# A change to a kernel

A Trainium2 kernel in raw Bass. Each change is traced through the code before it is run; then its result is given, and at the end why.

## The inputs

The reference program's inputs, by name, type and shape:

~~~text
L0_attn_x: float32 [1, 4096, 256]
L0_attn_ln_gamma: float32 [256]
L0_attn_ln_beta: float32 [256]
L0_attn_W_up: float32 [256, 256]
L0_attn_b_up: float32 [256]
L0_attn_conv_w: float32 [128, 1, 3]
L0_attn_conv_b: float32 [128]
L0_attn_W_delta: float32 [128, 128]
L0_attn_b_delta: float32 [128]
L0_attn_W_B: float32 [128, 64]
L0_attn_W_C: float32 [128, 64]
L0_attn_A_log: float32 [128, 64]
L0_attn_D: float32 [128]
L0_attn_W_down: float32 [128, 256]
L0_attn_b_down: float32 [256]
L0_ffn_gate: float32 [256, 8]
L0_ffn_experts_w1: float32 [8, 256, 1024]
L0_ffn_experts_w2: float32 [8, 1024, 256]
L0_ffn_experts_w3: float32 [8, 256, 1024]
~~~

## The kernel

This version passes the check below. Parts that the changes do not touch are left out, as marked.

~~~python
from contextlib import ExitStack
import numpy as np
import concourse.bass as bass
from concourse import mybir
P = 128
T, D, E, I, N = 4096, 256, 8, 1024, 64
NT = T // P
CH = 512
NC = T // CH
TC = CH // P
PAIRS = P // 2
QUADS = PAIRS // 4
PAIR_COUNT = NC * PAIRS
SLOT = 256
# ... lines 15 to 23 left out
H_RING, P_RING, B_RING, D_RING = 8, 8, 2, 4
SETS = 4
YH_RING = 6
EPS = 1e-5
F32, F32R, I32, U32 = mybir.dt.float32, mybir.dt.float32r, mybir.dt.int32, mybir.dt.uint32
ALU, ACT, AX = mybir.AluOpType, mybir.ActivationFunctionType, mybir.AxisListType
# ... lines 30 to 40 stand in the diff
        for k in range(KS):
            if k == TR and i + 1 < TILES:
                turns.append(("rows", i + 1, 0))
            turns.append(("step", i, k))
    return turns
def turns_by_pair():
    experts, done, by_pair = expert_turns(), 0, []
    live = LIVE_TILES * (KS + 1)
    for s in range(PAIR_COUNT):
        c, at, here = s // PAIRS, s % PAIRS, []
        if at in PRODUCT_AT and c + 1 < NC:
            here.append((PRODUCT_AT[at], c + 1, 0))
        elif at in DOWN_AT and c > 0:
# ... lines 54 to 76 left out
TURNS = [t for here in BY_PAIR for t in here]
NUMBER = {t: i for i, t in enumerate(TURNS)}
def work_at(s):
    c, at, here = s // PAIRS + 1, s % PAIRS, []
    if c < NC:
        for name, first in WORK_AT.items():
            if 0 <= at - first < WORK_PARTS.get(name, 1):
                here.append((name, c, at - first))
    return here
def mamba_and_experts(nc, x, gam, bet, w_up, b_up, conv_w, conv_b, w_dl, b_dl, w_b2, w_c2, a_log,
                      dvec, w_dn, b_dn, gate, w_all, c_ident, c_upper, c_pick, c_win, c_first,
                      c_start, c_token, out):
    with ExitStack() as ctx:
        def sb(name, shape, dt=F32):
            return ctx.enter_context(nc.sbuf_tensor(name, shape, dt))
        def sem(name):
            return ctx.enter_context(nc.semaphore(name))
        x_sorted = nc.dram_tensor("x_sorted", [TILES * SLOT, ROW], F32).ap()
        results = nc.dram_tensor("results", [2 * T + PADS * P, D], F32).ap()
# ... lines 96 to 102 stand in the diff
        spare = sb("spare", [P, 7, CH])
        wring = sb("wring", [P, KS, WROW])
# ... lines 105 to 111 stand in the diff
        goal = sb("goal", [P, TILES, SH, 2])
        xgT = sb("xgT", [P, 2, 2, SLOT])
        o_sb = sb("o_sb", [P, SH, D])
        th = sb("th", [P, SLOT])
        gt = sb("gt", [P, 2, SLOT])
        ue = sb("ue", [P, 2, SLOT])
        hid = sb("hid", [P, 4, SLOT])
        ident = sb("ident", [P, P])
# ... lines 120 to 123 left out
        vec = sb("vec", [P, 12])
        half = sb("half", [P, 5])
# ... lines 126 to 131 left out
        new_i = sb("new_i", [P, TILES], I32)
        live_i = sb("live_i", [P, TILES], I32)
        wup = hid[:, 0:2, :]
        upper, cpick = hid[:, 2, 0:P], hid[:, 2, P:P + 32]
        ones, first, start, token = (hid[:, 3, a:b] for a, b in ((0, P), (P, P + E), (P + E, P + E + TILES),
                                                                 (P + E + TILES, P + E + TILES + NT)))
# ... lines 138 to 148 stand in the diff
        pad_rows = arena[:, 0:PADS * ROW].rearrange("p (v c) -> p v c", c=ROW)
        stat = ring[:, 14, 0:6 * NT].rearrange("p (n k) -> p n k", k=6)
        mv = ring[:, 14, 192:192 + 2 * NT].rearrange("p (n k) -> p n k", k=2)
        rs, ve, root, ve2, root2 = (ring[:, 14, 256 + NT * k:256 + NT * (k + 1)] for k in range(5))
# ... lines 153 to 159 stand in the diff
            return rep[:, :, :].rearrange("p c t -> p (c t)")[:, c * (CH + 2) + at:c * (CH + 2) + at + CH]
        def cols(c):
            return slice(c * CH, (c + 1) * CH)
        def rows_of(slot):
            return ring[:, slot:slot + 2, :].rearrange("p a t -> p (a t)").rearrange("p (n c) -> p n c", c=D)
        OUT_AT, TANH_AT = (4 * SETS + 2, 4 * SETS + 4), (4 * SETS, 4 * SETS + 6)
        x_again = [a.rearrange("p (n c) -> p n c", c=D) for k in range(3) for a in (
            b_rep[:, 2 * k * CH:2 * (k + 1) * CH],
            c_rep[:, :, :].rearrange("p c t -> p (c t)")[:, 2 * k * CH:2 * (k + 1) * CH],
            spare[:, 2 * k:2 * k + 2, :].rearrange("p a t -> p (a t)"))]
        banks = [ctx.enter_context(nc.psum_tensor(f"bank{i}", [P, 512], F32)) for i in range(8)]
        a_bank, du_bank, y_bank = banks[0:2], banks[2:4], banks[4]
        gu_bank, o_bank = banks[5:7], banks[7]
# ... lines 173 to 194 stand in the diff
        s_gu, s_xgT, s_th, s_gt, s_ue, s_hid = (sem(k) for k in ("s_gu", "s_xgT", "s_th", "s_gt", "s_ue", "s_hid"))
        s_o, s_oev = sem("s_o"), sem("s_oev")
        s_res = sem("s_res")
        s_ld = [sem(f"s_ld{k}") for k in range(SETS)]
        s_again = sem("s_again")
# ... lines 200 to 207 stand in the diff
        block = ctx.enter_context(nc.Block())
        @block.sync
        def _(sp):
            sp.dma_start(ident[:, :], c_ident).then_inc(s_first, 16)
# ... lines 212 to 229 left out
            def store_parts(c):
                sp.wait_ge(s_dlt, (c + 1) * KD)
                sp.dma_start(delta_d[:, cols(c)], stage("dlt")).then_inc(s_partd, 16)
# ... lines 233 to 240 stand in the diff
                for n in range(2):
                    sp.dma_start(stack[64 * n:64 * n + 64, c % 2, :, :].bitcast(F32),
                                 parts_d[n, :, cols(c)].rearrange("(j c) t -> c j t", c=64)).then_inc(s_stack[c % 2], 16)
            def load_weights(i):
# ... lines 245 to 251 left out
                with sp.Else():
                    for k in range(KS):
                        ge(sp, s_o, KS * (i - 1) + k + 1)
                        sp.sem_inc(s_w[k], 16)
            store_parts(0)
# ... lines 257 to 266 stand in the diff
                    elif name == "stack":
                        load_stack(cc)
                if s == MOE_FIRST - 8:
                    sp.wait_ge(s_ytr, NC)
                    sp.wait_ge(s_table, 1)
                    load_weights(0)
                for turn, i, k in BY_PAIR[s]:
                    if turn == "step" and k == 0 and i:
                        load_weights(i)
                if s == (NC - 1) * PAIRS + 12:
                    sp.wait_ge(s_bm, spreads_until((NC - 1) * PAIRS))
# ... lines 278 to 283 stand in the diff
                if turn == "step" and k == 0:
                    load_weights(i)
            sp.wait_ge(s_gated, NC)
            sp.wait_ge(s_carry, NC * QUADS)
# ... lines 288 to 303 left out
            for k in range(2):
                sp.wait_ge(s_st[k], 16 * NC // 2)
        @block.gpsimd
        def _(pool):
            pool.wait_ge(s_mask, 2)
            pool.wait_ge(s_cst, 16 * CONSTS)
            chosen = cpick.rearrange("p (a c) -> p a c", c=2).unsqueeze(2).broadcast_to([P, QUADS, N, 2])
            for part in range(2):
# ... lines 312 to 317 stand in the diff
                k, n = j // NT, j % NT
                if j == NT:
                    pool.wait_ge(s_scat, 16 * NT)
                    pool.tensor_copy(xn[:, :, D].bitcast(U32), dest_i[:, 1, :])
                    pool.tensor_copy(xn[:, :, D + 1], prob[:, 1, :]).then_inc(s_meta, 1)
# ... lines 323 to 325 left out
            def state_by_c(s):
                c = s // PAIRS
                if s % PAIRS == 0:
                    pool.wait_ge(s_bcev, 2 * c + 2)
                pool.wait_ge(s_scan, s + 1)
                ge(pool, s_red, (s - P_RING) // 4 + 1)
                pool.tensor_tensor(p_ring[:, s % P_RING, :], h_ring[:, s % H_RING, :], of_chunk(c_rep, c, 2),
                                   ALU.mult).then_inc(s_hc, 1)
            def product_by_b(s):
                n, c = ORDER[s], s // PAIRS
                pool.wait_ge(s_bcev, 2 * c + 1)
                pool.wait_ge(s_du[n % 2], 16 * (n // 2 + 1))
                pool.tensor_tensor(product_with_b(s), product_with_b(s), b_rep[:, cols(c)], ALU.mult).then_inc(s_bp, 1)
            def bias_rows(c):
                pool.wait_ge(s_scat, 16 * 2 * NT)
                rows = xn[:, c * TC:(c + 1) * TC, 0:D]
                pool.tensor_tensor(rows, rows, bdn[:, :].unsqueeze(1).broadcast_to([P, TC, D]), ALU.add).then_inc(s_bias, 1)
            def hidden(i, kk):
# ... lines 344 to 347 left out
                pool.tensor_tensor(hid[:, k % 4, :], gt[:, k % 2, :], ue[:, k % 2, :], ALU.mult).then_inc(s_hid, 1)
# ... lines 349 to 361 left out
            for s in range(PAIR_COUNT):
                if s:
                    if not state_on_vector(s - 1):
                        state_by_c(s - 1)
                    after_turns(BY_PAIR[s - 1])
                if s + SCATTERS_FIRST < 2 * NT:
# ... lines 368 to 373 stand in the diff
            after_turns(BY_PAIR[PAIR_COUNT - 1])
            after_turns(BY_PAIR[PAIR_COUNT])
            scatter_results(TILES - 1)
            for c in range(NC):
                k = c % SETS
                pool.wait_ge(s_ld[k], 32 * (c // SETS + 1))
                pool.tensor_tensor(rows_of(4 * k), rows_of(4 * k), rows_of(4 * k + 2), ALU.add).then_inc(s_f, 1)
        @block.scalar
        def _(act):
            for q in range(4):
                act.wait_ge(s_stat, 8 * q + 3)
                act.activation(root[:, 8 * q:8 * q + 8], ve[:, 8 * q:8 * q + 8], ACT.Sqrt).then_inc(s_root, 1)
                for c in (2 * q, 2 * q + 1):
                    act.wait_ge(s_xtr, c + 1)
                    ge(act, s_logit, c - 1)
                    for h in range(2):
                        ins = act.activation(colsT[c % 2][:, h, :], banks[2 * (c % 2) + h][:, :], ACT.Copy)
                    ins.then_inc(s_xev, 1)
# ... lines 392 to 396 left out
            act.wait_ge(s_setup, 1)
            def scale_rows(c):
                ge(act, s_ytr, c - YH_RING + 1)
                for n in range(c * TC, (c + 1) * TC):
                    ins = act.activation(yh[:, n % (YH_RING * TC), :], xn[:, n, 0:D], ACT.Identity, scale=rs2[:, n:n + 1])
                ins.then_inc(s_yh, 1)
            def evict_columns(c):
                act.wait_ge(s_ytr, c + 1)
                if c < 2:
                    act.wait_ge(s_logit, NC - 1 + c)
                ge(act, s_lr, c - 1)
                for h in range(2):
                    src = banks[h] if c == 0 else gu_bank[h]
                    ins = act.activation(colsT[c % 2][:, h, :], src[:, :], ACT.Identity,
                                         bias=vec[:, 2 + h:3 + h], scale=vec[:, h:h + 1])
                ins.then_inc(s_yev, 1)
            def evict_halves(c):
                left, right = (banks[2], banks[3]) if c == 0 else (o_bank, gu_bank[0])
                act.wait_ge(s_lr, c + 1)
                act.activation(c_rep[:, c, 2:CH + 2], left[:, :], ACT.Identity, bias=vec[:, 4:5])
                if c < NC - 1:
                    act.activation(c_rep[:, c + 1, 0:2], left[:, CH - 2:CH], ACT.Identity, bias=vec[:, 4:5])
# ... lines 419 to 439 stand in the diff
                act.activation(of_chunk(c_rep, c, 2), product_bank(c, "c")[:, :], ACT.Copy).then_inc(s_bcev, 1)
            def load_delta(s):
                c, ch = s // PAIRS, 32 * (s % 4) + 2 * ((s % PAIRS) // 4)
                if s % PAIRS == 0:
                    act.wait_ge(s_partd, STORES * (c + 1))
                ge(act, s_exp, s - D_RING + 1)
                act.dma_start(dl_ring[:, s % D_RING, :], delta_d[ch:ch + 2, cols(c)].unsqueeze(0).broadcast_to([N, 2, CH])
                              ).then_inc(s_dl[s % D_RING], 16)
            def load_rows(i):
                ge(act, s_tr, i)
                rows = slice(i * SLOT, (i + 1) * SLOT)
                act.dma_start(xg[:, :, :], x_sorted[rows, 0:D].rearrange("(s p) c -> p s c", p=P)).then_inc(s_xg, 16)
                act.dma_start(goal[:, i, :, :], x_sorted[rows, D:ROW].rearrange("(s p) c -> p s c", p=P)).then_inc(s_xg, 16)
            def load_du(s):
                n, c, ch = ORDER[s], s // PAIRS, 32 * (s % 4) + 2 * ((s % PAIRS) // 4)
                act.wait_ge(s_partd, STORES * (c + 1))
                if n > 1:
                    act.wait_ge(s_scan, POOL_PAIRS[n - 2] + 1)
# ... lines 458 to 463 left out
            def tanh_and_up(i, kk):
# ... lines 465 to 467 left out
                act.activation(th[:, :], bank[:, 0:SLOT], ACT.Tanh, scale=0.5).then_inc(s_th, 1)
                ge(act, s_hid, k - 1)
                act.activation(ue[:, k % 2, :], bank[:, SLOT:2 * SLOT], ACT.Copy).then_inc(s_ue, 1)
            def evict_out(i):
                act.wait_ge(s_o, KS * (i + 1))
                ge(act, s_res, 16 * SH * i)
                for s in range(SH):
                    ins = act.activation(o_sb[:, s, :], o_bank[:, s * D:(s + 1) * D], ACT.Identity, scale=goal[:, i, s, 1:2])
                ins.then_inc(s_oev, 1)
            def save_carry(q):
                act.wait_ge(s_scan, 4 * q + 4)
                r, k = (4 * q) % H_RING, q % QUADS
                act.activation(carry[:, 4 * k:4 * k + 4], h_ring[:, r:r + 4, CH - 1], ACT.Copy).then_inc(s_carry, 1)
            def turns(here):
                for turn, i, k in here:
                    if turn == "rows":
                        evict_rows(i)
                        if i + 1 < TILES:
                            load_rows(i + 1)
                    elif turn == "delta":
                        softplus(i, 0)
                    elif turn == "b":
                        evict_b(i)
                    elif turn == "c":
                        evict_c(i)
                    elif turn == "step":
# ... lines 494 to 496 left out
            scale_rows(0)
            scale_rows(1)
            evict_columns(0)
            evict_halves(0)
# ... lines 501 to 506 stand in the diff
            softplus(0, 0)
            softplus(0, 1)
# ... lines 509 to 515 stand in the diff
            for s in range(D_RING - 1):
                load_delta(s)
            for s in range(PAIR_COUNT):
# ... lines 519 to 524 left out
                act.activation(a_bank[s % 2][:, :], dl_ring[:, s % D_RING, :], ACT.Exp,
                               scale=a_neg[:, s % PAIRS:s % PAIRS + 1]).then_inc(s_exp, 1)
                if s % 2 == 0 and s <= 2 * (NC - 2):
                    evict_halves(s // 2 + 1)
                if s % 2 == 1 and s <= 2 * (NC - 2) - 1:
                    evict_columns(s // 2 + 2)
# ... lines 531 to 538 stand in the diff
                    act.wait_ge(s_scat, 16 * 2 * NT)
                    load_rows(0)
# ... lines 541 to 544 left out
            for c in range(NC):
                act.wait_ge(s_f, c + 1)
                ge(act, s_fin, c - 1)
                act.activation(rows_of(TANH_AT[c % 2]), rows_of(4 * (c % SETS)), ACT.Tanh, scale=0.5).then_inc(s_tf, 1)
            act.wait_ge(s_xg, 32 * TILES)
        @block.vector
        def _(v):
# ... lines 552 to 557 left out
            for k in range(PADS):
                ins = v.tensor_scalar(pad_rows[:, k, D:D + 1].bitcast(U32), token[:, 0:1], float(2 * T + k * P), None, ALU.add)
            ins.then_inc(s_pad, 1)
            v.tensor_reduce(quarter[:, :], ident[:, :].rearrange("p (r k) -> p r k", k=32), AX.X, ALU.max).then_inc(s_mask, 1)
            n_st = [0]
            def stat_step(ins):
                n_st[0] += 1
                ins.then_inc(s_stat, 1)
# ... lines 566 to 572 left out
            for q in range(4):
                own = slice(8 * q, 8 * q + 8)
                v.wait_ge(s_x[q], 16)
                for n in range(8 * q, 8 * q + 8):
                    ins = v.bn_stats(stat[:, n, :], xn[:, n, 0:D])
                stat_step(ins)
                for n in range(8 * q, 8 * q + 8):
                    ins = v.bn_aggr(mv[:, n, :], stat[:, n, :])
# ... lines 581 to 584 left out
                for n in range(8 * q, 8 * q + 8):
                    ins = v.tensor_scalar(xn[:, n, 0:D], xn[:, n, 0:D], mv[:, n, 0:1], rs[:, n:n + 1], ALU.subtract, ALU.mult)
                    if n % TC == TC - 1:
                        ins.then_inc(s_norm1, 1)
            stat_step(v.tensor_tensor(ve2, mv[:, :, 1], rs, ALU.mult))
            stat_step(v.tensor_tensor(ve2, ve2, rs, ALU.mult))
            stat_step(v.tensor_scalar(ve2, ve2, EPS, None, ALU.add))
            v.wait_ge(s_mask, 1)
            v.tensor_tensor(mask[:, :], quarter[:, 0:2], quarter[:, 2:4], ALU.add).then_inc(s_mask, 1)
            v.wait_ge(s_cst, 16 * CONSTS)
            for m in range(2):
                v.tensor_copy(wbc[:, m, :].rearrange("p (n c) -> p n c", c=2), w_in[:, m, 0:N].unsqueeze(2).broadcast_to([P, N, 2]))
# ... lines 597 to 659 stand in the diff
                ins.then_inc(s_rt, 1)
                v.wait_ge(s_rt, n_rt[0])
            v.wait_ge(s_logit, NC)
# ... lines 663 to 671 left out
            def one_hot(top, hot):
                link(v.tensor_reduce(top, ne(lg), AX.X, ALU.max))
                link(v.tensor_tensor(ne(cand), ne(lg), wide(top), ALU.is_equal))
                link(v.tensor_tensor(ne(cand), ne(cand), descend, ALU.mult))
# ... lines 676 to 678 left out
            link(v.scalar_tensor_tensor(out=lg, in0=hot1, scalar=-3.0e38, in1=lg, op0=ALU.mult, op1=ALU.add))
            one_hot(m2, hot2)
# ... lines 681 to 688 stand in the diff
            v.wait_ge(s_cnt, 2)
            v.wait_ge(s_ones, 1)
            link(v.tensor_tensor_scan(out=incl, data0=small(11), data1=banks[7][:, 256:512], initial=0.0,
                                      op0=ALU.mult, op1=ALU.add))
            link(v.tensor_tensor(excl, incl, banks[7][:, 256:512], ALU.subtract))
            link(v.tensor_tensor(cnt, iv[:, :, NT - 1], xv[:, :, 0], ALU.subtract))
# ... lines 695 to 697 left out
            link(v.tensor_reduce(need, te, AX.X, ALU.add))
            link(v.tensor_scalar(pad, need, float(SLOT), None, ALU.mult))
            link(v.tensor_tensor_scan(out=ends, data0=ones[:, 0:E], data1=pad, initial=0.0, op0=ALU.mult, op1=ALU.add))
            link(v.tensor_tensor(shift, ends, pad, ALU.subtract))
# ... lines 702 to 709 stand in the diff
                link(v.tensor_copy(slot_i[:, k, :], den))
            v.wait_ge(s_rex2, 1)
            link(v.tensor_scalar(den, ratio, 1.0, None, ALU.add))
            link(v.reciprocal(den, den))
            link(v.tensor_scalar(prob[:, 0, :], den, 0.5, None, ALU.mult))
            v.tensor_tensor(prob[:, 1, :], prob[:, 0, :], ratio, ALU.mult)
            for k in range(2):
# ... lines 717 to 725 stand in the diff
                                 ends.unsqueeze(1).broadcast_to([P, TILES, E]), ALU.is_ge))
            link(v.tensor_reduce(te2, tl, AX.X, ALU.add))
            link(v.tensor_scalar(new, te2, float(E), None, ALU.is_lt))
            link(v.tensor_copy(live_i[:, :], new))
            link(v.tensor_scalar(te2, te2, float(E - 1), float(KS), ALU.min, ALU.mult))
# ... lines 731 to 735 left out
            def mult(s):
                c = s // PAIRS
                if s % PAIRS == 0:
                    v.wait_ge(s_bcev, 2 * c + 1)
                n = ORDER[s]
                v.wait_ge(s_sel, n + 1)
                if n >= B_RING:
                    v.wait_ge(s_scan, TENSOR_PAIRS[n - B_RING] + 1)
                v.tensor_tensor(product_with_b(s), du_bank[n % 2][:, :], b_rep[:, cols(c)], ALU.mult).then_inc(s_bm, 1)
            def scan(s):
                q = s % PAIRS
                v.wait_ge(s_exp, s + 1)
                v.wait_ge(s_bp if on_pool(s) else s_bm, ORDER[s] + 1)
# ... lines 749 to 751 left out
                v.tensor_tensor_scan(out=h_ring[:, s % H_RING, :], data0=a_bank[s % 2][:, :],
                                     data1=product_with_b(s), initial=carry[:, q:q + 1],
                                     op0=ALU.mult, op1=ALU.add).then_inc(s_scan, 1)
            def gates(here):
                for turn, i, kk in here:
                    if turn == "step":
# ... lines 758 to 760 left out
                        ge(v, s_hid, k - 1)
                        v.scalar_tensor_tensor(out=gt[:, k % 2, :], in0=th[:, :], scalar=1.0,
# ... lines 763 to 772 stand in the diff
                rows = xn[:, c * TC + 2 * h:c * TC + 2 * h + 2, 0:D]
                v.tensor_tensor(rows, rows, bank_of(("down", c, h))[:, :].rearrange("p (n c) -> p n c", c=D), ALU.add
                                ).then_inc(s_add, 1)
            def state_by_c(s):
                v.wait_ge(s_bcev, 2)
                v.wait_ge(s_scan, s + 1)
                ge(v, s_red, (s - P_RING) // 4 + 1)
                v.tensor_tensor(p_ring[:, s % P_RING, :], h_ring[:, s % H_RING, :], of_chunk(c_rep, 0, 2), ALU.mult
                                ).then_inc(s_hcv, 1)
            for s in range(PAIR_COUNT):
# ... lines 783 to 789 left out
                c, at = s // PAIRS, s % PAIRS
                if c and at == 5:
                    gate_chunk(c - 1)
# ... lines 793 to 806 stand in the diff
            gates(BY_PAIR[PAIR_COUNT])
            for h in range(2):
                add_rows(NC - 1, h)
            v.wait_ge(s_add, 2 * NC)
            v.wait_ge(s_again, 16 * NC)
            for c in range(NC):
                tf, mix = rows_of(TANH_AT[c % 2]), rows_of(4 * (c % SETS))
                v.wait_ge(s_tf, c + 1)
                v.scalar_tensor_tensor(out=tf, in0=tf, scalar=1.0, in1=mix, op0=ALU.add, op1=ALU.mult).then_inc(s_mix, 1)
                v.wait_ge(s_mix, 2 * c + 1)
                v.scalar_tensor_tensor(out=tf, in0=tf, scalar=0.5, in1=xn[:, c * TC:(c + 1) * TC, 0:D],
                                       op0=ALU.mult, op1=ALU.mult).then_inc(s_mix, 1)
                v.wait_ge(s_mix, 2 * c + 2)
                ge(v, s_st[c % 2], 16 * (c // 2))
                v.tensor_tensor(rows_of(OUT_AT[c % 2]), tf, x_again[c], ALU.add).then_inc(s_fin, 1)
        @block.tensor
        def _(pe):
            pe.wait_ge(s_first, 16 * 3)
            def transpose_chunk(src, n0, pair):
                for h in range(2):
                    for n in range(TC):
                        ins = pe.transpose(pair[h][:, n * P:(n + 1) * P], src[:, n0 + n, h * P:(h + 1) * P], ident[:, :])
                return ins
            def logits(c):
                pe.wait_ge(s_xev, c + 1)
                for n in range(TC):
                    for h in range(2):
                        ins = pe.matmul(banks[6][:, (c * TC + n) * E:(c * TC + n + 1) * E], colsT[c % 2][:, h, n * P:(n + 1) * P],
                                        gsb[:, h, :], start=(h == 0), stop=(h == 1))
                ins.then_inc(s_logit, 1)
            for c in range(NC):
                pe.wait_ge(s_norm1, c + 1)
                ge(pe, s_xev, c - 1)
                transpose_chunk(xn, c * TC, banks[2 * (c % 2):2 * (c % 2) + 2]).then_inc(s_xtr, 1)
# ... lines 841 to 843 left out
            def transpose_y(c):
                pe.wait_ge(s_yh, c + 1)
                if c == 0:
                    pe.wait_ge(s_xev, NC)
                elif c == 1:
                    pe.wait_ge(s_rt, 1)
                else:
                    pe.wait_ge(s_lrev, c)
                transpose_chunk(yh, (c % YH_RING) * TC, banks[0:2] if c == 0 else gu_bank).then_inc(s_ytr, 1)
            def left_right(c):
# ... lines 854 to 856 left out
                ge(pe, s_lrev, c)
                for m, bank in enumerate((banks[2], banks[3]) if c == 0 else (o_bank, gu_bank[0])):
                    for h in range(2):
                        ins = pe.matmul(bank[:, :], wup[:, h, m * P:(m + 1) * P], colsT[c % 2][:, h, :],
# ... lines 861 to 866 stand in the diff
                pe.matmul(product_bank(c, kind)[:, :], w, stage("u"), start=True, stop=True).then_inc(s_dp if kind == "delta" else s_bc, 1)
            pe.wait_ge(s_cst, 16 * CONSTS)
# ... lines 869 to 872 left out
            pe.matmul(banks[7][:, 0:256], upper, small(7), start=True, stop=True)
            pe.matmul(banks[7][:, 256:512], ones[:, :], small(7), start=True, stop=True).then_inc(s_cnt, 1)
# ... lines 875 to 881 stand in the diff
            live = {}
            def if_live(tile, products, bank, done):
# ... lines 884 to 890 left out
                with pe.Else():
                    pe.matmul(bank[:, 0:2], ident[:, :], ident[:, 0:2], start=True, stop=True).then_inc(done, 1)
            def reduce_quad(q):
                i = q % QUADS
                pe.wait_ge(s_hc, states(4 * q + 3, False))
# ... lines 896 to 911 stand in the diff
                i, r = k // KS, k % KS
                pe.wait_ge(s_hid, k + 1)
                if r == 0:
                    ge(pe, s_oev, i)
                def products():
                    for s in range(SH):
                        ins = pe.matmul(o_bank[:, s * D:(s + 1) * D], hid[:, k % 4, s * P:(s + 1) * P],
                                        wring[:, r, 4 * P:WROW], start=(r == 0 and s == 0), stop=(r == KS - 1),
                                        skip_group_check=True)
                    return ins
                if_live(i, products, o_bank, s_o)
            def transpose_rows(i):
                bank = bank_of(("rows", i, 0))
                pe.wait_ge(s_xg, 32 * (i + 1))
                def products():
                    for h in range(2):
                        for s in range(SH):
                            ins = pe.transpose(bank[:, h * SLOT + s * P:h * SLOT + (s + 1) * P],
# ... lines 930 to 932 left out
            def gate_and_up(i, kk):
# ... lines 934 to 937 left out
                def products():
                    for m in range(2):
                        for h in range(2):
                            ins = pe.matmul(bank[:, m * SLOT:(m + 1) * SLOT], wring[:, kk, (2 * m + h) * P:(2 * m + h + 1) * P],
# ... lines 942 to 944 left out
            def spread(s):
# ... lines 946 to 949 left out
                pe.matmul(du_bank[ORDER[s] % 2][:, :], pick[:, QUADS * (g % 2) + i16, :], stack[:, c % 2, g // 2, :],
                          start=True, stop=True).then_inc(s_sel, 1)
            def bank_free(n):
                if n < 2:
                    pe.wait_ge(s_lrev, NC)
                    return
                kind, t, k = TURNS[n - 2]
                if kind == "step":
                    pe.wait_ge(s_gt, KS * t + k + 1)
                elif kind == "rows":
# ... lines 960 to 967 stand in the diff
                for turn in here:
                    kind, t, k = turn
                    if kind == "step" and KS * t + k >= LAG:
                        expert_out(KS * t + k - LAG)
                    bank_free(NUMBER[turn])
                    if kind == "rows":
# ... lines 974 to 995 left out
def kernel(**inputs):
# ... lines 997 to 999 left out
    at, ff = "L0_attn_", "L0_ffn_"
    def cols(v, n):
        return np.ascontiguousarray(v.reshape(n, P).T)
# ... lines 1003 to 1027 left out
~~~

## The check

Each version is built for the chip and then run in the instruction-level simulator with its race detector on. The run must end, and the outputs must be finite and agree with the reference within bounds. A version can fail by a data race, a semaphore race, a deadlock, NaN or inf, wrong values, a read of memory that it has not written, or a refusal by the build. The simulator fills memory that was never written with NaN and refuses most reads of bytes that still belong to an earlier tile.

## Change 1, to the kernel above

~~~diff
--- before.py
+++ after.py
@@ -30,11 +30,11 @@
 SCATTERS_FIRST = 6
 MOE_FIRST = 62
 MOE_LIVE, LIVE_TILES = 484, 35
-WORK_AT = dict(conv=11, tanh=15, silu=16, clip=19, log=20, split=23, store=32, stack=36)
-WORK_PARTS = dict(conv=3, silu=3, log=2, split=7)
-PRODUCT_AT = {18: "delta", 21: "b", 24: "c"}
+WORK_AT = dict(tanh=15, sigmoid=16, silu=18, right=18, exp=22, ln=23, less=24, sum=25, round=30, low=31, store=33, stack=37)
+WORK_PARTS = dict(sum=4)
+PRODUCT_AT = {14: "conv", 20: "delta", 23: "b", 26: "c"}
 DOWN_AT = {6: 0, 8: 1}
-BIAS_AT, TAILS_AT = 61, 16
+BIAS_AT = 61
 def expert_turns():
     turns = [("rows", 0, 0)]
     for i in range(TILES):
@@ -96,7 +96,6 @@
         delta_d = nc.dram_tensor("delta_d", [P, T], F32).ap()
         du_d = nc.dram_tensor("du_d", [P, T], F32).ap()
         parts_d = nc.dram_tensor("parts_d", [2, P, T], F32).ap()
-        tails_d = nc.dram_tensor("tails_d", [P, 2, T], F32).ap()
         xn = sb("xn", [P, NT, ROW])
         b_rep = sb("b_rep", [P, T])
         c_rep = sb("c_rep", [P, NC, CH + 2])
@@ -105,7 +104,8 @@
         arena = sb("arena", [P, 24 * CH])
         stack = sb("stack", [P, 2, 2, CH], F32R)
         pick = sb("pick", [P, 2 * QUADS, P], F32R)
-        tails = sb("tails", [P, 2, CH])
+        sr = sb("sr", [P, 2, CH])
+        taps = sb("taps", [P, 4, P])
         carry = sb("carry", [P, PAIRS])
         a_neg = sb("a_neg", [P, PAIRS])
         xg = sb("xg", [P, SH, D])
@@ -138,11 +138,10 @@
         gsb = hid[:, 3, 2 * P - 2 * E:2 * P].rearrange("p (h e) -> p h e", h=2)
         w_in = ue[:, :, 0:P]
         yh = wring[:, :, :].rearrange("p k c -> p (k c)").rearrange("p (n c) -> p n c", c=D)
-        gated = tails[:, 0, :]
-        colsT = (xgT[:, :, :, :].rearrange("p a h t -> p a (h t)"), tails)
         prob, slot_i, dest_i = (route[:, 2 * k:2 * k + 2, :] for k in range(3))
         slot_i, dest_i = slot_i.bitcast(U32), dest_i.bitcast(U32)
         ring = arena[:, :].rearrange("p (r t) -> p r t", t=CH)
+        colsT = (xgT[:, :, :, :].rearrange("p a h t -> p a (h t)"), ring[:, 22:24, :])
         h_ring, p_ring = ring[:, 0:H_RING, :], ring[:, H_RING:H_RING + P_RING, :]
         b_ring = ring[:, H_RING + P_RING:H_RING + P_RING + B_RING, :]
         dl_ring = ring[:, H_RING + P_RING + B_RING:H_RING + P_RING + B_RING + D_RING, :]
@@ -153,7 +152,7 @@
         def small(k, n=NT * E):
             return ring[:, 16 + k // 2, (k % 2) * 256:(k % 2) * 256 + n]
         def stage(name):
-            return spare[:, dict(cv=0, dlt=0, thl=1, ud=1, thr=2, sr=2, u=3, hi=3, ex=4, ln=5, lo=5, wm=6, du=6)[name], :]
+            return spare[:, dict(thl=0, hi=0, thr=1, du=1, u=2, ex=3, ln=4, lo=4, dlt=5, wm=6)[name], :]
         def product_with_b(s):
             return ring[:, 22 + ORDER[s] % 2, :] if on_pool(s) else b_ring[:, ORDER[s] % B_RING, :]
         def of_chunk(rep, c, at):
@@ -173,22 +172,22 @@
         def bank_of(turn):
             return gu_bank[NUMBER[turn] % 2]
         def product_bank(c, kind):
-            return bank_of((kind, c, 0)) if c else banks[dict(delta=0, b=1, c=4)[kind]]
+            return bank_of((kind, c, 0)) if c else banks[dict(conv=3, delta=0, b=1, c=4)[kind]]
         s_x = [sem(f"s_x{i}") for i in range(4)]
         s_first, s_cst, s_pad, s_ones, s_pre, s_mask, s_pick = (sem(k) for k in ("s_first", "s_cst", "s_pad", "s_ones", "s_pre", "s_mask", "s_pick"))
         s_setup, s_aneg, s_norm1, s_yh, s_stat, s_root = (sem(k) for k in ("s_setup", "s_aneg", "s_norm1", "s_yh", "s_stat", "s_root"))
         s_xtr, s_xev, s_ytr, s_yev = (sem(k) for k in ("s_xtr", "s_xev", "s_ytr", "s_yev"))
         s_lr, s_lrev, s_logit = (sem(k) for k in ("s_lr", "s_lrev", "s_logit"))
         s_rt, s_rex, s_rex2, s_cnt, s_slot, s_table, s_scat, s_meta = (sem(k) for k in ("s_rt", "s_rex", "s_rex2", "s_cnt", "s_slot", "s_table", "s_scat", "s_meta"))
-        s_cvs, s_cv, s_tanh, s_u, s_ud = (sem(k) for k in ("s_cvs", "s_cv", "s_tanh", "s_u", "s_ud"))
-        s_dp, s_bc, s_bcev, s_sp, s_dlt = (sem(k) for k in ("s_dp", "s_bc", "s_bcev", "s_sp", "s_dlt"))
+        s_cv, s_tanh, s_sig, s_u, s_sr = (sem(k) for k in ("s_cv", "s_tanh", "s_sig", "s_u", "s_sr"))
+        s_dp, s_bc, s_bcev, s_sp, s_dlt, s_hi = (sem(k) for k in ("s_dp", "s_bc", "s_bcev", "s_sp", "s_dlt", "s_hi"))
         s_partd = sem("s_partd")
         s_stack = [sem("s_stack0"), sem("s_stack1")]
         s_du = [sem("s_du0"), sem("s_du1")]
         s_bp = sem("s_bp")
         s_dl = [sem(f"s_dl{i}") for i in range(D_RING)]
-        s_tails, s_sel, s_exp, s_bm, s_scan = (sem(k) for k in ("s_tails", "s_sel", "s_exp", "s_bm", "s_scan"))
-        s_carry, s_hc, s_hcv, s_red, s_gt2, s_gated = (sem(k) for k in ("s_carry", "s_hc", "s_hcv", "s_red", "s_gt2", "s_gated"))
+        s_sel, s_exp, s_bm, s_scan = (sem(k) for k in ("s_sel", "s_exp", "s_bm", "s_scan"))
+        s_carry, s_hc, s_hcv, s_red, s_gated = (sem(k) for k in ("s_carry", "s_hc", "s_hcv", "s_red", "s_gated"))
         s_dn, s_add, s_bias = (sem(k) for k in ("s_dn", "s_add", "s_bias"))
         s_w = [sem(f"s_w{i}") for i in range(KS)]
         s_xg, s_tr = sem("s_xg"), sem("s_tr")
@@ -200,8 +199,8 @@
         s_st = [sem("s_st0"), sem("s_st1")]
         s_f, s_tf, s_mix, s_fin = (sem(k) for k in ("s_f", "s_tf", "s_mix", "s_fin"))
         CONSTS = 19
-        KD = 7
-        STORES = 16 * 6
+        KD, KS_P = 5, 6
+        STORES = 16 * 4
         def ge(eng, s, n):
             if n > 0:
                 eng.wait_ge(s, n)
@@ -233,8 +232,6 @@
                 for n, name in enumerate(("hi", "lo")):
                     sp.dma_start(parts_d[n, :, cols(c)], stage(name)).then_inc(s_partd, 16)
                 sp.dma_start(du_d[:, cols(c)], stage("du")).then_inc(s_partd, 16)
-                sp.dma_start(tails_d[:, 0, cols(c)], stage("sr")).then_inc(s_partd, 16)
-                sp.dma_start(tails_d[:, 1, cols(c)], stage("ud")).then_inc(s_partd, 16)
             def load_stack(c):
                 sp.wait_ge(s_partd, STORES * (c + 1))
                 ge(sp, s_sel, spreads_until(PAIRS * (c - 1)))
@@ -257,10 +254,6 @@
             load_stack(0)
             for s in range(PAIR_COUNT):
                 c, at = s // PAIRS, s % PAIRS
-                if at == TAILS_AT:
-                    sp.wait_ge(s_lr, NC)
-                    ge(sp, s_dn, 2 * c)
-                    sp.dma_start(tails[:, :, :], tails_d[:, :, cols(c)]).then_inc(s_tails, 16)
                 for name, cc, r in work_at(s):
                     if name == "store":
                         store_parts(cc)
@@ -278,6 +271,7 @@
                     sp.wait_ge(s_bp, (NC - 1) * PAIRS - spreads_until((NC - 1) * PAIRS))
                     sp.wait_ge(s_hc, states((NC - 1) * PAIRS - 1, False))
                     sp.wait_ge(s_partd, STORES * NC)
+                    sp.wait_ge(s_red, QUADS * (NC - 1) + 1)
                     for c in range(NC):
                         sp.dma_start(x_again[c], x[0, cols(c), :].rearrange("(n p) c -> p n c", p=P)).then_inc(s_again, 16)
             for turn, i, k in BY_PAIR[PAIR_COUNT]:
@@ -312,6 +306,32 @@
                 ins = pool.tensor_scalar(pick[:, part * QUADS:(part + 1) * QUADS, :].rearrange("p a (n c) -> p a n c", c=2),
                                          chosen, mask[:, part:part + 1], None, ALU.mult)
             ins.then_inc(s_pick, 1)
+            def gate_of_right(c):
+                pool.wait_ge(s_sig, c + 1)
+                ge(pool, s_dn, 2 * (c - 1))
+                pool.tensor_tensor(sr[:, c % 2, :], stage("thr"), b_rep[:, cols(c)], ALU.mult).then_inc(s_sr, 1)
+            def delta_sum(c, part):
+                base = KD * c
+                if part == 0:
+                    pool.wait_ge(s_sp, KS_P * c + 5)
+                    pool.tensor_tensor(stage("dlt"), stage("dlt"), stage("ln"), ALU.add).then_inc(s_dlt, 1)
+                elif part == 1:
+                    pool.wait_ge(s_sp, KS_P * c + 6)
+                    pool.tensor_tensor(stage("wm"), stage("wm"), stage("ex"), ALU.subtract).then_inc(s_dlt, 1)
+                elif part == 2:
+                    pool.wait_ge(s_dlt, base + 2)
+                    pool.tensor_tensor(stage("dlt"), stage("dlt"), stage("wm"), ALU.subtract).then_inc(s_dlt, 1)
+                else:
+                    pool.wait_ge(s_dlt, base + 3)
+                    pool.wait_ge(s_u, c + 1)
+                    pool.tensor_tensor(stage("du"), stage("dlt"), stage("u"), ALU.mult).then_inc(s_dlt, 1)
+            def low_part(c):
+                pool.wait_ge(s_hi, c + 1)
+                pool.tensor_tensor(stage("lo").bitcast(F32R), stage("du"), stage("hi"), ALU.subtract).then_inc(s_dlt, 1)
+            gate_of_right(0)
+            for part in range(4):
+                delta_sum(0, part)
+            low_part(0)
             pool.wait_ge(s_slot, 1)
             pool.wait_ge(s_pre, 16 * PADS)
             def scatter_x(j):
@@ -368,6 +388,13 @@
                     scatter_x(s + SCATTERS_FIRST)
                 if s + 2 < PAIR_COUNT and on_pool(s + 2):
                     product_by_b(s + 2)
+                for name, c, r in work_at(s):
+                    if name == "right":
+                        gate_of_right(c)
+                    elif name == "sum":
+                        delta_sum(c, r)
+                    elif name == "low":
+                        low_part(c)
                 if s % PAIRS == BIAS_AT:
                     bias_rows(s // PAIRS)
             state_by_c(PAIR_COUNT - 1)
@@ -419,21 +446,34 @@
                 act.activation(b_rep[:, cols(c)], right[:, :], ACT.Identity, bias=half[:, 4:5], scale=0.5).then_inc(s_lrev, 1)
             def tanhs(c):
                 act.wait_ge(s_cv, c + 1)
-                act.activation(stage("thl"), stage("cv"), ACT.Tanh)
+                ge(act, s_partd, STORES * c)
+                act.activation(stage("thl"), product_bank(c, "conv")[:, :], ACT.Tanh, bias=half[:, 3:4])
                 act.activation(stage("thr"), b_rep[:, cols(c)], ACT.Tanh).then_inc(s_tanh, 1)
+            def sigmoids(c):
+                act.wait_ge(s_tanh, c + 1)
+                act.activation(stage("thl"), stage("thl"), ACT.Identity, bias=1.0)
+                act.activation(stage("thr"), stage("thr"), ACT.Identity, bias=1.0).then_inc(s_sig, 1)
             def softplus(c, part):
                 if part == 0:
                     act.wait_ge(s_dp, c + 1)
                     act.activation(stage("ex"), product_bank(c, "delta")[:, :], ACT.Abs, bias=vec[:, 10:11]).then_inc(s_sp, 1)
+                    act.activation(stage("dlt"), product_bank(c, "delta")[:, :], ACT.Relu, bias=vec[:, 10:11]).then_inc(s_sp, 1)
                 elif part == 1:
-                    act.wait_ge(s_sp, 3 * c + 1)
+                    act.wait_ge(s_sp, KS_P * c + 1)
                     act.activation(stage("ex"), stage("ex"), ACT.Exp, scale=-1.0).then_inc(s_sp, 1)
+                elif part == 2:
+                    act.wait_ge(s_sp, KS_P * c + 3)
+                    act.activation(stage("wm"), stage("ex"), ACT.Identity, bias=1.0).then_inc(s_sp, 1)
+                    act.activation(stage("ln"), stage("ex"), ACT.Ln, bias=1.0).then_inc(s_sp, 1)
                 else:
-                    act.wait_ge(s_sp, 3 * c + 2)
-                    act.activation(stage("ln"), stage("ex"), ACT.Ln, bias=1.0).then_inc(s_sp, 1)
+                    act.wait_ge(s_sp, KS_P * c + 4)
+                    act.activation(stage("wm"), stage("wm"), ACT.Identity, bias=-1.0).then_inc(s_sp, 1)
+            def high_part(c):
+                act.wait_ge(s_dlt, KD * c + 4)
+                act.activation(stage("hi").bitcast(F32R), stage("du"), ACT.Copy).then_inc(s_hi, 1)
             def evict_b(c):
                 act.wait_ge(s_bc, 2 * c + 1)
-                act.wait_ge(s_ud, 2 * c + 1)
+                act.wait_ge(s_sr, c + 1)
                 act.activation(b_rep[:, cols(c)], product_bank(c, "b")[:, :], ACT.Copy).then_inc(s_bcev, 1)
             def evict_c(c):
                 act.wait_ge(s_bc, 2 * c + 2)
@@ -501,6 +541,7 @@
             scale_rows(2)
             evict_columns(1)
             tanhs(0)
+            sigmoids(0)
             scale_rows(3)
             act.wait_ge(s_rex, 1)
             act.activation(small(4, NT), small(3, NT), ACT.Exp).then_inc(s_rex2, 1)
@@ -509,7 +550,11 @@
             evict_b(0)
             evict_c(0)
             softplus(0, 2)
-            for c in range(4, NC):
+            softplus(0, 3)
+            scale_rows(4)
+            scale_rows(5)
+            high_part(0)
+            for c in range(6, NC):
                 scale_rows(c)
             act.wait_ge(s_setup, 2)
             act.wait_ge(s_table, 1)
@@ -531,8 +576,12 @@
                 for name, c, r in work_at(s):
                     if name == "tanh":
                         tanhs(c)
-                    elif name == "log":
-                        softplus(c, 1 + r)
+                    elif name == "sigmoid":
+                        sigmoids(c)
+                    elif name in ("exp", "ln", "less"):
+                        softplus(c, 1 + ("exp", "ln", "less").index(name))
+                    elif name == "round":
+                        high_part(c)
                 if s % 4 == 1 and s >= 5:
                     save_carry((s - 5) // 4)
                 if s == MOE_FIRST - 2:
@@ -597,63 +646,20 @@
             v.tensor_scalar(half[:, 0:3], vec[:, 6:9], 0.5, None, ALU.mult)
             v.tensor_scalar(half[:, 3:4], vec[:, 9:10], 0.5, None, ALU.mult)
             v.tensor_scalar(half[:, 4:5], vec[:, 5:6], 0.5, None, ALU.mult).then_inc(s_setup, 1)
+            v.wait_ge(s_setup, 1)
+            for tap in range(3):
+                v.tensor_scalar(taps[:, tap, :], ident[:, :], half[:, tap:tap + 1], None, ALU.mult)
+            v.tensor_scalar(taps[:, 3, :], ident[:, :], vec[:, 11:12], None, ALU.mult)
             v.wait_ge(s_root, 5)
             refine(rs2[:, :], root2, ve2)
             v.wait_ge(s_aneg, 1)
             v.tensor_scalar(a_neg[:, :], a_neg[:, :], -1.0, None, ALU.mult).then_inc(s_setup, 1)
-            def conv(c, tap):
-                cv = stage("cv")
-                if tap == 0:
-                    ge(v, s_partd, STORES * c)
-                    v.wait_ge(s_lrev, c + 1)
-                    v.tensor_scalar(cv, of_chunk(c_rep, c, 2), half[:, 2:3], half[:, 3:4], ALU.mult, ALU.add).then_inc(s_cvs, 1)
-                else:
-                    v.wait_ge(s_cvs, 2 * c + tap)
-                    v.scalar_tensor_tensor(out=cv, in0=of_chunk(c_rep, c, 2 - tap), scalar=half[:, 2 - tap:3 - tap],
-                                           in1=cv, op0=ALU.mult, op1=ALU.add).then_inc(s_cvs if tap == 1 else s_cv, 1)
-            def silu(c, part):
-                if part == 0:
-                    v.wait_ge(s_tanh, c + 1)
-                    v.scalar_tensor_tensor(out=stage("u"), in0=stage("thl"), scalar=1.0, in1=stage("cv"),
-                                           op0=ALU.add, op1=ALU.mult).then_inc(s_u, 1)
-                elif part == 1:
-                    v.scalar_tensor_tensor(out=stage("sr"), in0=stage("thr"), scalar=1.0, in1=b_rep[:, cols(c)],
-                                           op0=ALU.add, op1=ALU.mult).then_inc(s_ud, 1)
-                else:
-                    v.wait_ge(s_u, c + 1)
-                    v.wait_ge(s_ud, 2 * c + 1)
-                    v.scalar_tensor_tensor(out=stage("ud"), in0=stage("u"), scalar=vec[:, 11:12], in1=stage("sr"),
-                                           op0=ALU.mult, op1=ALU.mult).then_inc(s_ud, 1)
-            def clip(c):
-                v.wait_ge(s_sp, 3 * c + 1)
-                v.tensor_scalar(stage("dlt"), product_bank(c, "delta")[:, :], vec[:, 10:11], 0.0, ALU.add, ALU.max
-                                ).then_inc(s_dlt, 1)
-            def split(c, part):
-                dlt, du, wm = stage("dlt"), stage("du"), stage("wm")
-                hi, lo = (stage(name).bitcast(F32R) for name in ("hi", "lo"))
-                base = c * KD
-                if part == 0:
-                    v.wait_ge(s_sp, 3 * c + 3)
-                    v.tensor_scalar(wm, stage("ex"), 1.0, -1.0, ALU.add, ALU.add).then_inc(s_dlt, 1)
-                elif part == 1:
-                    v.wait_ge(s_dlt, base + 1)
-                    v.tensor_tensor(dlt, stage("ln"), dlt, ALU.add)
-                elif part == 2:
-                    v.wait_ge(s_dlt, base + 2)
-                    v.tensor_tensor(wm, wm, stage("ex"), ALU.subtract).then_inc(s_dlt, 1)
-                elif part == 3:
-                    v.wait_ge(s_dlt, base + 3)
-                    v.tensor_tensor(dlt, dlt, wm, ALU.subtract).then_inc(s_dlt, 1)
-                elif part == 4:
-                    v.wait_ge(s_dlt, base + 4)
-                    v.tensor_tensor(du, dlt, stage("u"), ALU.mult).then_inc(s_dlt, 1)
-                elif part == 5:
-                    v.wait_ge(s_dlt, base + 5)
-                    v.wait_ge(s_bc, 2 * c + 2)
-                    v.tensor_copy(hi, du).then_inc(s_dlt, 1)
-                else:
-                    v.wait_ge(s_dlt, base + 6)
-                    v.tensor_tensor(lo, du, hi.bitcast(F32), ALU.subtract).then_inc(s_dlt, 1)
+            def silu(c):
+                v.wait_ge(s_sig, c + 1)
+                if c:
+                    v.wait_ge(s_red, QUADS * (c - 1) + 1)
+                v.scalar_tensor_tensor(out=stage("u"), in0=product_bank(c, "conv")[:, :], scalar=half[:, 3:4], in1=stage("thl"),
+                                       op0=ALU.add, op1=ALU.mult).then_inc(s_u, 1)
             n_rt = [0]
             def link(ins):
                 n_rt[0] += 1
@@ -681,8 +687,6 @@
             v.tensor_tensor(apart, m2, m1, ALU.subtract).then_inc(s_rex, 1)
             v.tensor_tensor(msk.rearrange("p (e n) -> p n e", n=NT), ne(hot1), ne(hot2), ALU.add).then_inc(s_cnt, 1)
             link(v.memset(small(11), 1.0))
-            for tap in range(3):
-                conv(0, tap)
             incl, excl, slotf, tmp = small(8), small(9), small(10), small(1)
             iv, xv, sv = (a.rearrange("p (e n) -> p e n", n=NT) for a in (incl, excl, slotf))
             cnt, pad, ends, shift, need = (ring[:, 17, 96 + 8 * k:104 + 8 * k] for k in range(5))
@@ -702,8 +706,7 @@
             link(v.tensor_tensor(shift, shift, xv[:, :, 0], ALU.subtract))
             link(v.tensor_tensor(slotf, excl, banks[7][:, 0:256], ALU.add))
             link(v.tensor_tensor(sv, sv, shift.unsqueeze(2).broadcast_to([P, E, NT]), ALU.add))
-            for part in range(3):
-                silu(0, part)
+            silu(0)
             for k, hot in enumerate((hot1, hot2)):
                 link(v.tensor_tensor(ne(tmp), ne(hot), slotf.rearrange("p (e n) -> p n e", n=NT), ALU.mult))
                 link(v.tensor_reduce(den, ne(tmp), AX.X, ALU.add))
@@ -717,9 +720,6 @@
                 v.tensor_scalar(dest_i[:, k, :], token[:, :], float(k * T), None, ALU.add)
             v.tensor_scalar(xn[:, :, D].bitcast(U32), token[:, :], 0.0, None, ALU.add)
             v.tensor_copy(xn[:, :, D + 1], prob[:, 0, :]).then_inc(s_slot, 1)
-            clip(0)
-            for part in range(7):
-                split(0, part)
             tl = ring[:, 16, 0:TILES * E].rearrange("p (t e) -> p t e", e=E)
             te2, new = ring[:, 16, 400:400 + TILES], ring[:, 16, 450:450 + TILES]
             link(v.tensor_tensor(tl, start[:, :].unsqueeze(2).broadcast_to([P, TILES, E]),
@@ -763,10 +763,8 @@
                                                in1=bank_of((turn, i, kk))[:, 0:SLOT], op0=ALU.add, op1=ALU.mult).then_inc(s_gt, 1)
             def gate_chunk(c):
                 v.wait_ge(s_red, QUADS * (c + 1))
-                v.wait_ge(s_tails, 16 * (c + 1))
-                v.tensor_tensor(gated, y_bank[:, :], tails[:, 0, :], ALU.mult).then_inc(s_gt2, 1)
-                v.wait_ge(s_gt2, c + 1)
-                v.tensor_tensor(gated, gated, tails[:, 1, :], ALU.add).then_inc(s_gated, 1)
+                v.wait_ge(s_sr, c + 1)
+                v.tensor_tensor(sr[:, c % 2, :], y_bank[:, :], sr[:, c % 2, :], ALU.mult).then_inc(s_gated, 1)
             def add_rows(c, h):
                 v.wait_ge(s_dn, 2 * c + h + 1)
                 v.wait_ge(s_bias, c + 1)
@@ -793,14 +791,8 @@
                 if c and at - 2 in DOWN_AT:
                     add_rows(c - 1, DOWN_AT[at - 2])
                 for name, cc, r in work_at(s):
-                    if name == "conv":
-                        conv(cc, r)
-                    elif name == "silu":
-                        silu(cc, r)
-                    elif name == "clip":
-                        clip(cc)
-                    elif name == "split":
-                        split(cc, r)
+                    if name == "silu":
+                        silu(cc)
             scan(PAIR_COUNT - 1)
             gates(BY_PAIR[PAIR_COUNT - 1])
             gate_chunk(NC - 1)
@@ -861,6 +853,13 @@
                                         start=(h == 0), stop=(h == 1))
                 ins.then_inc(s_lr, 1)
             def product(c, kind):
+                if kind == "conv":
+                    pe.wait_ge(s_lrev, c + 1)
+                    for tap in range(3):
+                        ins = pe.matmul(product_bank(c, kind)[:, :], taps[:, tap, :], of_chunk(c_rep, c, tap),
+                                        start=(tap == 0), stop=(tap == 2))
+                    ins.then_inc(s_cv, 1)
+                    return
                 if kind == "delta":
                     pe.wait_ge(s_u, c + 1)
                 w = wdl[:, :] if kind == "delta" else wbc[:, "bc".index(kind), :]
@@ -875,7 +874,7 @@
             transpose_y(1)
             pe.wait_ge(s_setup, 2)
             pe.wait_ge(s_lrev, 1)
-            for kind in ("delta", "b", "c"):
+            for kind in ("conv", "delta", "b", "c"):
                 product(0, kind)
             pe.wait_ge(s_pick, 1)
             pe.wait_ge(s_table, 1)
@@ -896,16 +895,18 @@
                 ge(pe, s_hcv, states(4 * q + 3, True))
                 if i == 0:
                     pe.wait_ge(s_bcev, 2)
-                    ge(pe, s_gt2, q // QUADS)
+                    ge(pe, s_gated, q // QUADS)
+                    pe.wait_ge(s_u, q // QUADS + 1)
+                    pe.matmul(y_bank[:, :], taps[:, 3, :], stage("u"), start=True, stop=False, skip_group_check=True)
                 for g in range(4):
                     ins = pe.matmul(y_bank[32 * g:32 * g + 32, :], win[:, 30 - 2 * i:62 - 2 * i],
-                                    p_ring[:, (4 * q + g) % P_RING, :], start=(i == 0), stop=(i == QUADS - 1),
+                                    p_ring[:, (4 * q + g) % P_RING, :], start=False, stop=(i == QUADS - 1),
                                     skip_group_check=True)
                 ins.then_inc(s_red, 1)
             def down(c, h):
                 pe.wait_ge(s_gated, c + 1)
                 for n in range(2):
-                    ins = pe.matmul(bank_of(("down", c, h))[:, n * D:(n + 1) * D], gated[:, (2 * h + n) * P:(2 * h + n + 1) * P],
+                    ins = pe.matmul(bank_of(("down", c, h))[:, n * D:(n + 1) * D], sr[:, c % 2, (2 * h + n) * P:(2 * h + n + 1) * P],
                                     wdn[:, :], start=True, stop=True)
                 ins.then_inc(s_dn, 1)
             def expert_out(k):
@@ -960,8 +961,10 @@
                     pe.wait_ge(s_xgT, t + 1)
                 elif kind == "down":
                     pe.wait_ge(s_add, 2 * t + k + 1)
+                elif kind == "conv":
+                    pe.wait_ge(s_u, t + 1)
                 elif kind == "delta":
-                    pe.wait_ge(s_dlt, KD * t + 1)
+                    pe.wait_ge(s_sp, KS_P * t + 2)
                 else:
                     pe.wait_ge(s_bcev, 2 * t + 1 + "bc".index(kind))
             def turns(here):
~~~

### Trace

1. Hunks in order.
- Tables: `WORK_AT` is renamed and retimed; `PRODUCT_AT` gains `14: "conv"`; `TAILS_AT` goes.
- DRAM/SBUF: `tails_d` and `tails` go; `sr` [P,2,CH] and `taps` [P,4,P] come.
- `colsT[1]` moves to ring slots 22-23; the `stage` slots are remapped; the conv(0) product takes `banks[3]`.
- Semaphores: `s_sig`, `s_sr`, `s_hi` come; `s_cvs`, `s_ud`, `s_tails`, `s_gt2` go. KD=5, KS_P=6, STORES=64.
- SP: four stores per chunk; an extra `s_red` wait before the `x_again` loads.
- Pool: `gate_of_right`, `delta_sum`, `low_part`.
- Scalar: `tanhs` reads PSUM; `sigmoids`, a longer `softplus`, `high_part`.
- Vector: builds `taps`; one `silu`; `gate_chunk` in place in `sr`.
- PE: conv as three matmuls, D·u seeded into `y_bank`, `bank_free` for conv and delta.

2. Arithmetic. The old tap t used offset 2-t with `half[2-t]`; the new one pairs offset `tap` with `half[tap]`, the same sum. The bias `half[:, 3:4]` is added in both the tanh and `silu`. The old output y·sr + u·D·sr equals the new (y + D·u)·sr. `sr` is (1+tanh)·b_rep in both. No value fault appears here.

3. Are `taps` ready for PE? Vector waits `s_setup` 1, writes `taps`, then increments `s_setup` to 2 with `a_neg`. PE has `pe.wait_ge(s_setup, 2)` before product(0, "conv"). The VectorE queue is strict FIFO, so the increment follows the writes.

4. Semaphore totals. `s_sp` gets Abs 1, Relu 2, Exp 3, Identity 4, Ln 5, minus-one 6: KS_P=6. `s_dlt` gets sum, subtract, subtract, multiply, low: KD=5. Stores are dlt, hi, lo, du, 4·16=64. For c=1, `high_part` waits 5+4=9, and `store_parts(1)` waits 10. These agree.

5. Slot sharing. hi takes thl's slot 0: `high_part` needs `s_dlt` 5c+4, whose multiply waited `s_u` c+1, after `silu` read thl. du takes thr's slot 1, which `gate_of_right` read earlier on Pool. lo takes ln's slot 4, read in part 0. The next chunk's writes follow `ge(act, s_partd, STORES * c)` in Scalar order. u is reread by PE for y; `silu(c)` waits `s_red` 16(c-1)+1, the first quad of chunk c-1. Closed.

6. `y_bank`. One start=True matmul covers all 128 partitions, then the four 32-row groups use start=False. The Trainium skill's page "PSUM — Partial Sum Buffer" says that a write without the first flag adds where the bit is set, so they add onto D·u. `ge(pe, s_gated, q // QUADS)` protects the previous chunk. `silu` and `gate_chunk` each have one PSUM input, which is legal on VectorE.

7. `sr`: `gate_of_right(c)` waits `s_dn` 2(c-1), so down(c-2) has read that half. `x_again` overwrites u, and the new `s_red` wait for 113 covers the last seeding read.

8. Can `colsT[1]` in slots 22-23 meet a du load? evict_columns(7) occurs at s=11. The definition of `on_pool` is left out; for pairs of chunk 1 onward `s_partd` 128 follows delta(1), well after left_right(7). Chunk 0 stays undecided by the printed lines.

9. Operands: `bias=-1.0` on Identity is a new constant. The Trainium skill allows an immediate bias in ACTIVATE; how the builder supplies this one is not printed.

10. Prologue order. Scalar runs tanhs(0), sigmoids(0), then the `s_rex` wait. PE conv(0) needs `s_lrev` 1 from evict_halves(0), issued earlier. Vector silu(0) needs `s_sig` 1; delta(0) needs `s_u` 1; Pool then needs `s_sp` 6, given by `softplus(0, 3)` before `high_part(0)`. No cycle. `banks[3]` is free by `s_lrev` 1, and delta(0) waits `s_u` before any spread reuses it.

11. Does the rotating bank of a later conv free in time? `bank_free(n)` waits on `TURNS[n - 2]`; for conv it is `pe.wait_ge(s_u, t + 1)`. The conv turn sits at position 14, while `silu` is issued by Vector at position 18. In chunk 0 no expert turns exist before s=62: conv 14, delta 20, b 23, and b waits `s_u` long after `silu`. Closed for that chunk.

12. Chunk 1: conv of chunk 2 is at s=78. Expert turns are dense there. `yh` fills `wring` with 6·4·256=6144 columns if KS=8 and WROW=768, consistent with I/P=8. Then live = 35·9 = 315 turns between 62 and 484, about 0.75 per pair, and more on pairs without a special turn. So pairs 79, 80, 81 normally carry two or three turns, and conv's n+2 is at 80 or 81. The exact pacing (lines 54-76) is left out, but avoiding two turns in 15-17 of every chunk would take a deliberate gap, and the conv entry was only now added.

13. Take n+2 = an expert step at s=80. PE stops in `bank_free` on `s_u` ≥ 3. Vector ends with `gates(BY_PAIR[PAIR_COUNT - 1])` after its loop, so iteration s handles `gates(BY_PAIR[s - 1])`. Iteration 81 therefore runs the gates of the step at 80. That gate reads `th` and `bank_of(...)[:, 0:SLOT]`, made from the very matmul PE is holding. `silu(2)` comes only in iteration 82. Vector is a strict FIFO queue, so `s_u` stays at 2.

14. Would n+2 at s=81 escape? Its gates belong to iteration 82. The post-loop order is `scan`, `gates`, `gate_chunk`, and in the loop the scan and gates fall before the printed `gate_chunk` and work loop, so they most likely precede `silu` as well. A rows turn is not gated and could escape, but only one turn in nine is rows, and six later convs offer the same trap.

15. Did the older timing share this? Delta at 18 was freed by `clip` at 19, and n+2 could be at 20 at the earliest, gated in iteration 21. Down at 8 was freed by `add_rows` at 10, with n+2 gated in iteration 11. Both freed within two pairs. Conv takes four. The new delta is freed by Scalar's Relu in its own turn, which is safe.

16. Weighing. Values, slots and counts close. The cycle is PE waiting `s_u`, Vector waiting a gate result, and `silu` behind that gate. It is fixed by queue order on every schedule, given two turns in positions 15-17. The ring 22-23 reuse and the -1.0 bias remain lesser risks. The forecast is a hang in chunk 1 near s=80.

Verdict before the run: it deadlocks (chance of passing: 22 in 100).

### Result

The version deadlocked.

~~~text
DeadlockException: Deadlock detected!
simulate(): machine quiescent with 5 timeline(s) still parked — deadlock:
  Core 0: ACT waits for PE, PE waits for DVE, DVE waits for ACT.
  The program has branches, so an instruction said to be still to come may never run.
  Core 0: ACT is stuck at I-8506 (EventSemaphore, just before kernel.py:508): s_gu (Sem175) is 10 and must be >= 11. PE I-19908 (Matmult, kernel.py:942) would add 1, but comes 4 instructions after I-19904, where PE is stuck; 357 more instructions would add to it.
  Core 0: PE is stuck at I-19904 (EventSemaphore, just before kernel.py:942): s_u (Sem135) is 2 and must be >= 3. DVE I-14321 (TensorScalarPtr, kernel.py:661) would add 1, but comes 10 instructions after I-14304, where DVE is stuck; 5 more instructions would add to it.
  Core 0: DVE is stuck at I-14304 (EventSemaphore, just before kernel.py:762): s_th (Sem177) is 10 and must be >= 11. ACT I-8507 (Activation, kernel.py:508) would add 1, but comes 1 instruction after I-8506, where ACT is stuck; 301 more instructions would add to it.
  Core 0: PL is stuck at I-4570 (EventSemaphore, just before kernel.py:368): s_gt (Sem178) is 10 and must be >= 11. DVE I-14305 (TensorScalarPtr, kernel.py:762) would add 1, but comes 1 instruction after I-14304, where DVE is stuck; 301 more instructions would add to it.
  Core 0: SP is stuck at I-367 (EventSemaphore, just after kernel.py:247): s_o (Sem181) is 8 and must be >= 9. PE I-19914 (Matmult, kernel.py:919) would add 1, but comes 8 instructions after I-19904, where PE is stuck; 359 more instructions would add to it.
~~~

## Trying a fix

Steps 11 to 13 found it. PE's `s_u` 2 of 3 is the `bank_free` wait behind conv of chunk 2; DVE's `s_th` 10 of 11 is its gate, queued before `silu(2)`; ACT's `s_gu` 10 of 11 needs the held matmul. Scalar must empty the bank in its conv turn.

~~~diff
--- before.py
+++ after.py
@@ -31,5 +31,5 @@
 MOE_FIRST = 62
 MOE_LIVE, LIVE_TILES = 484, 35
-WORK_AT = dict(tanh=15, sigmoid=16, silu=18, right=18, exp=22, ln=23, less=24, sum=25, round=30, low=31, store=33, stack=37)
+WORK_AT = dict(sigmoid=16, silu=18, right=18, exp=22, ln=23, less=24, sum=25, round=30, low=31, store=33, stack=37)
 WORK_PARTS = dict(sum=4)
 PRODUCT_AT = {14: "conv", 20: "delta", 23: "b", 26: "c"}
@@ -448,5 +448,7 @@
                 act.wait_ge(s_cv, c + 1)
                 ge(act, s_partd, STORES * c)
+                ge(act, s_red, QUADS * (c - 1) + 1)
                 act.activation(stage("thl"), product_bank(c, "conv")[:, :], ACT.Tanh, bias=half[:, 3:4])
+                act.activation(stage("u"), product_bank(c, "conv")[:, :], ACT.Identity, bias=half[:, 3:4])
                 act.activation(stage("thr"), b_rep[:, cols(c)], ACT.Tanh).then_inc(s_tanh, 1)
             def sigmoids(c):
@@ -525,4 +527,6 @@
                         if i + 1 < TILES:
                             load_rows(i + 1)
+                    elif turn == "conv":
+                        tanhs(i)
                     elif turn == "delta":
                         softplus(i, 0)
@@ -575,7 +579,5 @@
                     evict_columns(s // 2 + 2)
                 for name, c, r in work_at(s):
-                    if name == "tanh":
-                        tanhs(c)
-                    elif name == "sigmoid":
+                    if name == "sigmoid":
                         sigmoids(c)
                     elif name in ("exp", "ln", "less"):
@@ -659,6 +661,5 @@
                 if c:
                     v.wait_ge(s_red, QUADS * (c - 1) + 1)
-                v.scalar_tensor_tensor(out=stage("u"), in0=product_bank(c, "conv")[:, :], scalar=half[:, 3:4], in1=stage("thl"),
-                                       op0=ALU.add, op1=ALU.mult).then_inc(s_u, 1)
+                v.tensor_tensor(stage("u"), stage("u"), stage("thl"), ALU.mult).then_inc(s_u, 1)
             n_rt = [0]
             def link(ins):
@@ -963,5 +964,5 @@
                     pe.wait_ge(s_add, 2 * t + k + 1)
                 elif kind == "conv":
-                    pe.wait_ge(s_u, t + 1)
+                    pe.wait_ge(s_tanh, t + 1)
                 elif kind == "delta":
                     pe.wait_ge(s_sp, KS_P * t + 2)
~~~

`bank_free` now waits on `s_tanh`, raised in Scalar's own conv turn after both reads of the bank, so no expert gate stands in between. Scalar writes `stage("u")` only after `s_red` 16(c-1)+1. Two risks remain: the first quad's reduction must precede that turn on PE, likely since `gate_chunk` already runs at 5, and `sigmoids` at 16 must follow the turn of 14, like `exp` 22 after delta 20. A hidden race over slots 22-23 is possible. Chance of passing: 77 in 100.

The patched version passed the check.

The cycle is gone on the simulator; the patched version was not run on a chip. The patch cures it and keeps the change, giving up the fused bias add in `silu` for one more Scalar copy. The first-quad order and the place of Scalar's turns were guessed at left-out lines; the pass shows that neither closes a cycle. "Must precede that turn on PE" is too strong: the first quad may also come after it, if nothing ahead of it on PE waits for Scalar's conv turn. "Scalar must empty the bank" is too strong: a release by Vector ahead of the gate would do. The `s_red` wait left in `silu` was not tested alone.

## Why change 1 failed

The rule is in `bank_free`: a bank's release may not stand, in its queue, behind work that needs the turn reusing that bank. Before the change Vector computed conv from `c_rep` in SBUF, so conv held no bank. A chip would hang too: the Trainium skill's PSUM page calls the ScalarE and VectorE queues strict FIFO, so the silu cannot pass the blocked gate. Not run on a chip.

The trace in hindsight. The trace's forecast was right, and step 13 decided it.

Step 14 is false in "six later convs": after pair 78 they stand at 142, 206, 270, 334 and 398, five; six counts 78 itself.

Step 12's pacing, step 13's pair 80 and gate iteration, step 14's order of gate before silu, and step 15's earliest pairs for n+2 rested on left-out lines. The message settles that the silu comes behind the gate and that a step follows conv early enough; it does not give the pair.

The patched version leaves slots 22-23 and `bias=-1.0`, the doubts of steps 8 and 9, as they were, so the check accepts both.

To carry over. When a new product joins a rotation of PSUM banks, find the engine that releases its bank and check that no instruction ahead of that release in the same queue needs, directly or through other engines, the work of the turn that reuses the bank or of anything queued behind that turn.
